# A change to a kernel

A Trainium2 kernel in Tile for eight cores. Each change is traced through the code before it is run; then its result is given, and at the end why.

## The inputs

From the reference program:

~~~python
kernel_name = 'mk_vit_tower_d1_tok_img4096_r4_5c1ca8'
~~~

The reference program's inputs, by name, type and shape, before any split over the cores:

~~~text
x: bfloat16 [64, 128, 64, 2]
L0_tok_log_dt: bfloat16 [128, 2]
L0_tok_Lambda: bfloat16 [64, 2]
L0_attn_Wq: bfloat16 [1024, 1024]
L0_attn_Wk: bfloat16 [1024, 256]
L0_attn_Wv: bfloat16 [1024, 256]
L0_attn_Wo: bfloat16 [1024, 1024]
L0_ffn_A: bfloat16 [8, 16, 1024]
L0_ffn_B: bfloat16 [8, 1024, 16]
L0_ffn_Wr: bfloat16 [8, 1024]
L0_ffn_br: bfloat16 [8]
~~~

## The kernel

This version passes the check below.

~~~python
import contextlib
import math
import ml_dtypes
import numpy as np
import concourse.bass as bass
from concourse import mybir
from concourse.libnrt import (
    CoreAddress,
    get_dma_mask_from_physical,
    logical_to_physical_core_id,
)
BF = mybir.dt.bfloat16
F32 = mybir.dt.float32
ALU = mybir.AluOpType
ACTF = mybir.ActivationFunctionType
AX = mybir.AxisListType
ENG = mybir.EngineType
GROUPS = [list(range(8))]
H_L = 16
NB1 = 16
NB2 = 16
NA = 4
J_B1, J_B2, J_A, J_DEN, J_NUM = 0, 16, 32, 36, 37
NJ = 38
MAGIC = float(1.5 * 2 ** 23)
EPS_LN = 1e-5
EPS_REC = 1e-7
def input_shard_spec():
    return {
        "x": (None, ("core_a", "core_b", "hbm"), None, None),
        "L0_tok_log_dt": (("core_a", "core_b", "hbm"), None),
    }
def _consts():
    p = np.arange(128)
    ident = np.eye(128, dtype=np.float32)
    rot = np.zeros((128, 128), np.float32)
    for d in range(128):
        if d % 32 < 16:
            rot[d + 16, d] = -1.0
        else:
            rot[d - 16, d] = 1.0
    t = np.arange(128, dtype=np.float32)
    inv = (1.0 / 500000.0 ** (np.arange(0, 32, 2, dtype=np.float32) / 32)).astype(np.float32)
    fr = t[None, :] * inv[p % 16][:, None]
    cos, sin = np.cos(fr), np.sin(fr)
    mt = np.zeros((128, NJ), np.float32)
    mt[:, J_B1:J_B1 + 16] = 16 * np.arange(16)
    mt[:, J_B2:J_B2 + 16] = np.arange(16)
    mt[:, J_A:J_A + 4] = 256 * np.arange(4)
    mt[:, J_DEN] = 1024
    mt[:, J_NUM] = 1
    ph = np.zeros((128, 2, NJ), np.float32)
    ph[:, 0, :] = 0.25
    ph[:, 1, :] = 0.0
    re = p < 64
    ph[:, 0, J_B2:J_B2 + 16] = np.where(re, 0.25, 0.5)[:, None]
    ph[:, 1, J_B2:J_B2 + 16] = np.where(re, 0.5, 0.75)[:, None]
    f32 = np.concatenate([ident, cos, sin], axis=1).astype(np.float32)
    small = np.concatenate([mt, ph.reshape(128, -1)], axis=1).astype(np.float32)
    b16 = np.concatenate([ident, rot, -rot, np.ones((128, 128), np.float32)], axis=1)
    return f32, small, b16.astype(ml_dtypes.bfloat16)
def _plan(arm):
    rank = arm.logical % 8
    base = arm.logical - rank
    me = arm.pa.phys
    phys = [logical_to_physical_core_id(base + r, arm.node_id_4) for r in range(8)]
    can = [0xFFFF if r == rank else get_dma_mask_from_physical(me, phys[r]) for r in range(8)]
    near = [r for r in range(8) if can[r] == 0xFFFF]
    far = [r for r in range(8) if can[r] != 0xFFFF]
    assert len(near) == len(far) == 4
    assert all(can[r] == can[far[0]] and can[r].bit_count() == 8 for r in far)
    mask = {r: can[r] if r in far else 0xFFFF ^ can[far[0]] for r in range(8)}
    i = near.index(rank)
    order = [r for j in range(4) for r in (near[(i + 1 + j) % 4], far[(i + j) % 4])]
    return rank, phys, mask, order
def kernel(tc, ins, outs):
    with contextlib.ExitStack() as stk:
        _body(tc, ins, outs, stk.enter_context)
def _body(tc, ins, outs, enter):
    nc = tc.nc
    out = outs[0]
    x, log_dt, lam = ins["x"], ins["L0_tok_log_dt"], ins["L0_tok_Lambda"]
    wq_d, wk_d, wv_d, wo_d = (ins["L0_attn_W" + c] for c in "qkvo")
    a_d, b_d, wr_d, br_d = (ins["L0_ffn_" + c] for c in ("A", "B", "Wr", "br"))
    cf_np, cs_np, cb_np = _consts()
    cf_d = nc.inline_tensor(cf_np, name="cf32")
    cs_d = nc.inline_tensor(cs_np, name="cs32")
    cb_d = nc.inline_tensor(cb_np, name="cb16")
    V, S, G, T = nc.vector, nc.scalar, nc.gpsimd, nc.tensor
    def bc(ap, axis, shape):
        return ap.unsqueeze(axis).to_broadcast(shape)
    sb = enter(tc.sbuf_pool(name="sb", bufs=1))
    tkc = tc.sbuf_pool(name="tk", bufs=1)
    tk = tkc.__enter__()
    pac = tc.sbuf_pool(name="pa", bufs=1)
    pa = pac.__enter__()
    ps = enter(tc.psum_pool(name="ps", bufs=2))
    ps4 = enter(tc.psum_pool(name="ps4", bufs=4))
    def bank(tag="acc", dt=F32, n=512):
        return (ps4 if tag == "S" else ps).tile([128, n], dt, name=tag, tag=tag)
    gat = nc.dram_tensor("gat", [7, 4, 128, 1024], BF)
    ph2c = tc.sbuf_pool(name="ph2", bufs=1, side="right")
    ph2 = ph2c.__enter__()
    recv = [ph2.tile([128, 8, 9, 4, H_L], BF, name=f"recv{i}") for i in range(2)]
    ccc = tc.collective(replica_groups=GROUPS, shared_outs=[recv[0][:], recv[1][:]], sems=2)
    cc = ccc.__enter__()
    cf = sb.tile([128, cf_np.shape[1]], F32, name="cf")
    cb = sb.tile([128, 512], BF, name="cb")
    xin = pa.tile([128, 8, 64, 2], BF, name="xin")
    ldt = pa.tile([128, H_L, 2], BF, name="ldt")
    lamt = sb.tile([128, 2], BF, name="lamt")
    wq = tk.tile([128, 8, 1024], BF, name="wq")
    wkv = ph2.tile([128, 8, 512], BF, name="wkv")
    wo = sb.tile([128, 8, 1024], BF, name="wo")
    anat = tk.tile([128, 1024], BF, name="anat")
    wrnat = sb.tile([8, 1024], BF, name="wrnat")
    bnat = tk.tile([128, 8, 8, 16], BF, name="bnat")
    brt = sb.tile([128, 8], BF, name="brt")
    cs = sb.tile([128, 3 * NJ], F32, name="cs")
    nc.sync.dma_start(out=ldt[:].rearrange("p h v -> p (h v)"), in_=log_dt[:, :].flatten().partition_broadcast(128))
    nc.gpsimd.dma_start(out=lamt[0:64, :], in_=lam[:, :])
    nc.gpsimd.dma_start(out=lamt[64:128, :], in_=lam[:, :])
    nc.sync.dma_start(out=cs[:], in_=cs_d[:, :])
    xr = x[:, :, :, :].rearrange("(i c) h n v -> (c h) i (n v)", i=8)
    nc.sync.dma_start(out=cb[:], in_=cb_d[:, :])
    nc.sync.dma_start(out=xin[:].rearrange("p i n v -> p i (n v)"), in_=xr)
    wr_ = lambda w: w[:, :].rearrange("(a b p) n -> p b a n", a=4, b=2, p=128)
    nc.sync.dma_start(out=anat[:], in_=a_d[:, :, :].rearrange("h r d -> (h r) d"))
    nc.sync.dma_start(out=wrnat[:], in_=wr_d[:, :])
    wo_r = wo_d[:, :].rearrange("(j p) n -> p j n", p=128)
    for i in range(2):
        nc.sync.dma_start(out=wo[:, 4 * i:4 * i + 4], in_=wo_r[:, 4 * i:4 * i + 4])
    for b in range(2):
        nc.sync.dma_start(out=wkv[:, 4 * b:4 * b + 4, 0:256], in_=wr_(wk_d)[:, b])
        nc.sync.dma_start(out=wkv[:, 4 * b:4 * b + 4, 256:512], in_=wr_(wv_d)[:, b])
    for b in range(2):
        nc.sync.dma_start(out=wq[:, 4 * b:4 * b + 4, :], in_=wr_(wq_d)[:, b])
    nc.sync.dma_start(out=brt[:], in_=br_d[:].partition_broadcast(128))
    nc.sync.dma_start(out=cf[:], in_=cf_d[:, :])
    for oc in range(8):
        nc.sync.dma_start(out=bnat[:, oc], in_=b_d[:, 128 * oc:128 * oc + 128, :].rearrange("h p r -> p h r"))
    ident32 = cf[:, 0:128]
    cos = cf[:, 128:256]
    sin = cf[:, 256:384]
    mt = cs[:, 0:NJ]
    ph = cs[:, NJ:3 * NJ].rearrange("p (v j) -> p v j", v=2)
    ident = cb[:, 0:128]
    rotT = cb[:, 128:256]
    nrotT = cb[:, 256:384]
    ones = cb[:, 384:512]
    dt_ = sb.tile([128, H_L, 2], F32, name="dt_")
    table6 = lambda: S.add_instruction(mybir.InstLoadActFuncSet(
        act_func_set_id=6, name=nc.get_next_instruction_name(), engine=ENG.Activation))
    acts = tc.manual_schedule(engines={ENG.Activation})
    acts.__enter__()
    table6()
    S.activation(dt_[:], ldt[:], ACTF.Exp)
    lamf = sb.tile([128, 2], F32, name="lamf")
    V.tensor_copy(lamf[:], lamt[:])
    gt0 = sb.tile([128, 1], F32, name="gt0")
    V.tensor_scalar(gt0[:], lamf[:, 0:1], 0.0, None, ALU.is_gt)
    sgn = sb.tile([128, 1], F32, name="sgn")
    V.tensor_scalar(sgn[:], gt0[:], -2.0, 1.0, ALU.mult, ALU.add)
    pm = sb.tile([128, 1], F32, name="pm")
    V.tensor_scalar(pm[:], gt0[:], 1023.0, None, ALU.mult)
    mts = sb.tile([128, NJ], F32, name="mts")
    V.tensor_copy(mts[:, 0:J_A], mt[:, 0:J_A])
    V.tensor_scalar(mts[:, J_A:J_A + 4], mt[:, J_A:J_A + 4], pm[:], None, ALU.subtract)
    V.tensor_scalar(mts[:, J_DEN:], mt[:, J_DEN:], sgn[:], None, ALU.mult)
    dl = sb.tile([128, 2, H_L], F32, name="dl")
    V.tensor_scalar(dl[:, 1], dt_[:, :, 1], lamf[:, 1:2], float(1 / (2 * math.pi)), ALU.mult, ALU.mult)
    V.tensor_scalar(dl[:, 0], dt_[:, :, 0], lamf[:, 0:1], None, ALU.mult)
    argr = pa.tile([128, NJ, H_L], F32, name="argr")
    u = pa.tile([128, NJ, H_L], F32, name="u")
    mag = pa.tile([128, NJ, H_L], F32, name="mag")
    V.tensor_tensor(argr[:], bc(mts[:], 2, [128, NJ, H_L]), bc(dl[:, 0], 1, [128, NJ, H_L]), ALU.mult)
    S.activation(mag[:], argr[:], ACTF.Exp)
    V.tensor_tensor(u[:], bc(mts[:], 2, [128, NJ, H_L]), bc(dl[:, 1], 1, [128, NJ, H_L]), ALU.mult)
    uu = pa.tile([128, 2, NJ, H_L], F32, name="uu")
    for v in range(2):
        V.tensor_tensor(uu[:, v], u[:], bc(ph[:, v], 2, [128, NJ, H_L]), ALU.add)
    rnd = pa.tile([128, 2, NJ, H_L], F32, name="rnd")
    V.tensor_scalar(rnd[:], uu[:], MAGIC, MAGIC, ALU.add, ALU.subtract)
    V.tensor_tensor(uu[:], uu[:], rnd[:], ALU.subtract)
    sn = pa.tile([128, 2, NJ, H_L], F32, name="sn")
    epst = sb.tile([128, 1], F32, name="epst")
    V.memset(epst[:], EPS_LN)
    warm = sb.tile([128, 1], F32, name="warm")
    S.activation(warm[:], epst[:], ACTF.Sin)
    S.activation(sn[:], uu[:], ACTF.Sin, scale=6.283185)
    table6()
    S.activation(warm[:], epst[:], ACTF.Ln)
    acts.__exit__(None, None, None)
    ec = sb.tile([128, 2, 6, H_L], F32, name="ec")
    for v in range(2):
        V.tensor_tensor(ec[:, v], sn[:, v, J_A:], mag[:, J_A:], ALU.mult)
    tb = sb.tile([128, 2, 32, H_L], BF, name="tb")
    for v in range(2):
        V.tensor_tensor(tb[:, v], sn[:, v, 0:32], mag[:, 0:32], ALU.mult)
    sm = lambda n: sb.tile([128, H_L], F32, name=n)
    dr, nr = sm("dr"), sm("nr")
    G.tensor_scalar(dr[:], ec[:, 0, 4], -1.0, None, ALU.add)
    G.tensor_scalar(nr[:], ec[:, 0, 5], -1.0, None, ALU.add)
    di, ni = ec[:, 1, 4], ec[:, 1, 5]
    lr, li = lamf[:, 0:1], lamf[:, 1:2]
    xr_, xi_, t1, t2 = sm("xr_"), sm("xi_"), sm("t1"), sm("t2")
    G.tensor_scalar(t1[:], di, li, None, ALU.mult)
    G.tensor_scalar(t2[:], di, lr, None, ALU.mult)
    V.scalar_tensor_tensor(xr_[:], dr[:], lr, t1[:], ALU.mult, ALU.subtract)
    V.scalar_tensor_tensor(xi_[:], dr[:], li, t2[:], ALU.mult, ALU.add)
    m2, m3 = sm("m2"), sm("m3")
    G.tensor_tensor(m2[:], xr_[:], xr_[:], ALU.mult)
    G.tensor_tensor(m3[:], xi_[:], xi_[:], ALU.mult)
    V.scalar_tensor_tensor(m2[:], m2[:], EPS_REC, m3[:], ALU.add, ALU.add)
    q = sm("q")
    V.reciprocal(q[:], m2[:])
    G.tensor_tensor(xr_[:], xr_[:], q[:], ALU.mult)
    G.tensor_tensor(xi_[:], xi_[:], q[:], ALU.mult)
    cr, ci = sm("cr"), sm("ci")
    G.tensor_tensor(t1[:], nr[:], xr_[:], ALU.mult)
    G.tensor_tensor(t2[:], ni, xi_[:], ALU.mult)
    G.tensor_tensor(m2[:], ni, xr_[:], ALU.mult)
    G.tensor_tensor(m3[:], nr[:], xi_[:], ALU.mult)
    G.tensor_tensor(cr[:], t1[:], t2[:], ALU.add)
    G.tensor_tensor(ci[:], m2[:], m3[:], ALU.subtract)
    sa = [128, NA, H_L]
    da = sb.tile([128, 2, NA + 1, H_L], F32, name="da")
    tq = sb.tile([128, 2, NA, H_L], F32, name="tq")
    G.tensor_tensor(da[:, 0, 0:4], ec[:, 0, 0:4], bc(cr[:], 1, sa), ALU.mult)
    G.tensor_tensor(tq[:, 0], ec[:, 1, 0:4], bc(ci[:], 1, sa), ALU.mult)
    G.tensor_tensor(da[:, 1, 0:4], ec[:, 1, 0:4], bc(cr[:], 1, sa), ALU.mult)
    G.tensor_tensor(tq[:, 1], ec[:, 0, 0:4], bc(ci[:], 1, sa), ALU.mult)
    G.tensor_tensor(da[:, 0, 0:4], da[:, 0, 0:4], tq[:, 0], ALU.subtract)
    G.tensor_tensor(da[:, 1, 0:4], da[:, 1, 0:4], tq[:, 1], ALU.add)
    G.tensor_tensor(tq[:, :, 0:2], da[:, :, 0:2], da[:, :, 2:4], ALU.add)
    G.tensor_tensor(da[:, :, 4], tq[:, :, 0], tq[:, :, 1], ALU.add)
    G.tensor_scalar(da[:, :, 4], da[:, :, 4], -1.0 / 1024, None, ALU.mult)
    y = sb.tile([128, 2, NA + 1, H_L], BF, name="y")
    G.tensor_copy(y[0:64, 0], da[0:64, 0])
    G.tensor_copy(y[64:128, 0], da[64:128, 1])
    G.tensor_scalar(y[0:64, 1], da[0:64, 1], -1.0, None, ALU.mult)
    G.tensor_copy(y[64:128, 1], da[64:128, 0])
    ftab = tk.tile([128, NB1, NB2, H_L], BF, name="ftab")
    ftmp = pa.tile([128, NB1, NB2, H_L], BF, name="ftmp")
    fs = [128, NB1, NB2, H_L]
    V.tensor_tensor(ftab[:], bc(tb[:, 0, 0:16], 2, fs), bc(tb[:, 0, 16:32], 1, fs), ALU.mult)
    V.tensor_tensor(ftmp[:], bc(tb[:, 1, 0:16], 2, fs), bc(tb[:, 1, 16:32], 1, fs), ALU.mult)
    V.tensor_tensor(ftab[:], ftab[:], ftmp[:], ALU.add)
    fsum = sb.tile([128, 2, 2, H_L], F32, name="fsum")
    V.tensor_reduce(fsum[:], tb[:].rearrange("p v (f b) h -> p v f h b", f=2), AX.X, ALU.add)
    fbar = sb.tile([128, H_L], BF, name="fbar")
    G.tensor_tensor(fsum[:, :, 0], fsum[:, :, 0], fsum[:, :, 1], ALU.mult)
    G.tensor_tensor(fbar[:], fsum[:, 0, 0], fsum[:, 1, 0], ALU.add)
    x12 = tk.tile([128, 2, 2, 8, 4, H_L], BF, name="x12")
    for v in range(2):
        for sh in range(2):
            pt = bank(("acc", "pv")[sh])
            for i in range(4):
                for d in range(2):
                    T.matmul(pt[64 * d:64 * d + 64, 128 * i:128 * i + 128], lhsT=xin[:, 4 * sh + i, :, v], rhs=ident,
                             start=True, stop=True)
            S.copy(x12[:, v, :, 4 * sh:4 * sh + 4].rearrange("p f s c h -> p s f (c h)"),
                   pt[:].rearrange("p (s f e) -> p s f e", s=4, f=2))
    g = tk.tile([128, 2, NA + 1, 32, H_L], BF, name="g")
    gt = tk.tile([128, NA + 1, 32, H_L], BF, name="gt")
    gs = [128, NA + 1, 32, H_L]
    pac.__exit__(None, None, None)
    pbc = tc.sbuf_pool(name="pb", bufs=1)
    pb = pbc.__enter__()
    send = [pb.tile([128, 8, 9, 4, H_L], BF, name=f"send{i}") for i in range(2)]
    for hf in range(2):
        for v, o in ((0, g[:, hf]), (1, gt[:])):
            V.tensor_tensor(o, bc(x12[:, v, hf].rearrange("p s c h -> p (s c) h"), 1, gs), bc(y[:, v], 2, gs), ALU.mult)
        V.tensor_tensor(g[:, hf], g[:, hf], gt[:], ALU.add)
        for h in range(H_L):
            pt = bank("S")[:, 0:288]
            T.matmul(pt, lhsT=fbar[:, h:h + 1].to_broadcast([128, 128]), rhs=bc(g[:, hf, 4, :, h], 1, [128, 9, 32]),
                     start=True, stop=False, skip_group_check=True)
            for b in range(2):
                T.matmul(pt[:, 128 * b:128 * b + 128], lhsT=ftab[:, 8 * b:8 * b + 8, :, h].rearrange("p x y -> p (x y)"),
                         rhs=g[:, hf, 0:4, :, h], start=False, stop=(b == 1), skip_group_check=True)
            o = send[hf][:, :, :, :, h].rearrange("p s k c -> p k s c")
            i_ = pt.rearrange("p (k s c) -> p k s c", k=9, s=8)
            if hf == 0 or h % 2 == 0:
                S.copy(o, i_)
            else:
                V.tensor_copy(o, i_)
        for arm in tc.SwitchCoreId([ENG.Pool], n=128):
            rank, phys, mask, order = _plan(arm)
            for r in order:
                ca = CoreAddress.from_physical(phys[r])
                cc.remote_dma(recv[hf][:, rank], send[hf][:, r], remote_sem=cc.sems[hf], pid=ca.pnc, routing_id=ca.rid,
                              dma_engine_mask=mask[r])
    wqp = ph2.tile([128, 8, 2, 4, 128], BF, name="wqp")
    for gh in range(2):
        src = wq[:].rearrange("p k (gh g r d) -> p gh k g r d", gh=2, g=4, r=4)[:, gh]
        for r in range(4):
            G.tensor_copy(wqp[:, :, gh, r, :].rearrange("p k (g d) -> p k g d", g=4), src[:, :, :, r, :])
    NL = 137
    act = sb.tile([128, 8, NL], BF, name="act")
    G.memset(act[:, :, 136:137], 1.0)
    l0 = lambda k: (k % 4) * 256 + (k // 4) * 128
    for k in range(8):
        pt = bank("pv", BF, 1024)
        T.transpose(pt[:, 0:128], anat[:, l0(k):l0(k) + 128], ident)
        T.transpose(pt[:, 128:136], wrnat[:, l0(k):l0(k) + 128], ident[0:8, 0:8])
        S.copy(act[:, k, 0:136], pt[:, 0:136])
    rsa = sb.tile([128, 136], F32, name="rsa")
    pt = bank()
    for k in range(8):
        T.matmul(pt[:, 0:136], lhsT=ones, rhs=act[:, k, 0:136], start=(k == 0), stop=(k == 7))
    S.copy(rsa[:], pt[:, 0:136])
    woa = sb.tile([128, 8, NL], BF, name="woa")
    for j in range(8):
        pt = bank("acc", BF, 1024)
        for k in range(8):
            T.transpose(pt[:, 128 * k:128 * k + 128], wo[:, j, l0(k):l0(k) + 128], ident)
        wot = tk.tile([128, 8, 128], BF, name="wot", bufs=2)
        S.copy(wot[:].rearrange("p k n -> p (k n)"), pt[:])
        pw = bank("pv")
        for k in range(8):
            T.matmul(pw[:, 0:NL], lhsT=wot[:, k], rhs=act[:, k], start=(k == 0), stop=(k == 7))
        S.copy(woa[:, j], pw[:, 0:NL])
    b2 = sb.tile([128, 1024], BF, name="b2")
    pt = bank("acc", BF, 1024)
    for oc in range(8):
        T.transpose(pt[:, 128 * oc:128 * oc + 128], bnat[:, oc].rearrange("p h r -> p (h r)"), ident)
    S.mul(b2[:], pt[:], 16.0)
    hT = sb.tile([128, 9, 8, 128], BF, name="hT")
    pbc.__exit__(None, None, None)
    tkc.__exit__(None, None, None)
    wk2 = enter(tc.sbuf_pool(name="wk2", bufs=2, reuse_waits="tile"))
    wk1 = enter(tc.sbuf_pool(name="wk1", bufs=1, reuse_waits="tile"))
    rstd = sb.tile([128, 8], F32, name="rstd")
    ksc = sb.tile([128, 2, 2, 4], F32, name="ksc")
    nmu = sb.tile([128, 8], F32, name="nmu")
    var = sb.tile([128, 8], F32, name="var")
    csr = ph2.tile([128, 2, 8, 128], BF, name="csr")
    vt = sb.tile([128, 2, 2, 4, 4, 33], BF, name="vt")
    G.memset(vt[:].rearrange("p f g c j e -> p (f g c j) e")[:, :, 32:33], 1.0)
    def receive(hf):
        c4 = slice(4 * hf, 4 * hf + 4)
        cc.wait_inc(cc.sems[hf], 64, acquire=[recv[hf][:]])
        for r in range(8):
            o, i_ = hT[:, :, c4, 16 * r:16 * r + 16], recv[hf][:, r]
            if hf == 0 and r % 3 == 2:
                S.copy(o, i_)
            else:
                V.tensor_copy(o, i_)
    sqs = {}
    def stats_a(hf):
        c4 = slice(4 * hf, 4 * hf + 4)
        sq = sqs[hf] = ph2.tile([128, 8, 4, 128], BF, name="sq", tag="sq")
        for e in range(4):
            o, i_ = (t.rearrange("p k c t -> p k (c t)") for t in (sq[:, 2 * e:2 * e + 2], hT[:, 2 * e:2 * e + 2, c4, :]))
            if hf == 0 and e % 2 == 0:
                S.activation(o, i_, ACTF.Square)
            else:
                V.tensor_tensor(o, i_, i_, ALU.mult)
    def stats_b(hf):
        c4 = slice(4 * hf, 4 * hf + 4)
        sq = sqs[hf]
        st = bank("pv")
        for c in range(4):
            for k in range(8):
                T.matmul(st[:, 2 * c:2 * c + 1], lhsT=sq[:, k, c, :], rhs=ones[:, 0:1], start=(k == 0), stop=(k == 7))
            T.matmul(st[:, 2 * c + 1:2 * c + 2], lhsT=hT[:, 8, 4 * hf + c, :], rhs=ident[:, 0:1], start=True, stop=True)
        stv = st[:, 0:8].rearrange("p (c v) -> p c v", v=2)
        S.activation(var[:, c4], stv[:, :, 0], ACTF.Ln, scale=1.0 / 1024, bias=epst[:])
        S.activation(rstd[:, c4], var[:, c4], ACTF.Exp, scale=-0.5)
        V.tensor_copy(nmu[:, c4], stv[:, :, 1])
        for gh in range(2):
            V.tensor_scalar(ksc[:, hf, gh], rstd[:, c4], float(32 ** -0.5), None, ALU.mult)
    def stats_c(hf):
        c4 = slice(4 * hf, 4 * hf + 4)
        rr = bank("pv")
        for c in range(4):
            T.matmul(rr[:, 128 * c:128 * c + 128], lhsT=rstd[:, 4 * hf + c:4 * hf + c + 1].to_broadcast([128, 128]),
                     rhs=ident32, start=True, stop=True)
        rv = rr[:].rearrange("p (c t) -> p c t", c=4)
        for v, tab in ((0, cos), (1, sin)):
            V.tensor_tensor(csr[:, v, c4], rv, bc(tab, 1, [128, 4, 128]), ALU.mult)
    def proj(hf):
        c4 = slice(4 * hf, 4 * hf + 4)
        rhs = lambda k: recv[hf][:, :, k].rearrange("p r c t -> p c r t")
        Q1 = wk2.tile([128, 2, 4, 4, 128], BF, name="Q1", tag="Q1")
        Q2 = wk2.tile([128, 2, 4, 4, 128], BF, name="Q2", tag="Q2")
        K1 = wk2.tile([128, 2, 4, 128], BF, name="K1", tag="K1")
        K2 = wk2.tile([128, 2, 4, 128], BF, name="K2", tag="K2")
        QK[hf] = (Q1, Q2, K1, K2)
        def kproj(gh):
            pt = bank()
            for k in range(8):
                T.matmul(pt[:].rearrange("p (c r t) -> p c r t", c=4, r=8), lhsT=wkv[:, k, 128 * gh:128 * gh + 128], rhs=rhs(k), start=(k == 0), stop=(k == 7))
            kc = ph2.tile([128, 4, 128], BF, name="kc", tag="kc", bufs=2)
            ks = ph2.tile([128, 4, 128], BF, name="ks", tag="ks", bufs=2)
            pv = pt[:].rearrange("p (c t) -> p c t", c=4)
            V.tensor_tensor(kc[:], pv, bc(cos, 1, [128, 4, 128]), ALU.mult)
            V.tensor_tensor(ks[:], pv, bc(sin, 1, [128, 4, 128]), ALU.mult)
            return kc, ks
        def krot(gh, kc, ks):
            pr = bank("pv")
            T.matmul(pr[:], lhsT=rotT, rhs=ks[:].rearrange("p c t -> p (c t)"), start=True, stop=True)
            V.tensor_tensor(K1[:, gh].rearrange("p c t -> p (c t)"), pr[:], kc[:].rearrange("p c t -> p (c t)"), ALU.add)
        def krot2(gh):
            p2 = bank("pv")
            T.matmul(p2[:], lhsT=nrotT, rhs=K1[:, gh].rearrange("p c t -> p (c t)"), start=True, stop=True)
            S.copy(K2[:, gh].rearrange("p c t -> p (c t)"), p2[:])
        def qproj(gh, r):
            pt = bank()
            for k in range(8):
                T.matmul(pt[:].rearrange("p (c r t) -> p c r t", c=4, r=8), lhsT=wqp[:, k, gh, r, :], rhs=rhs(k), start=(k == 0), stop=(k == 7))
            qb = ph2.tile([128, 4, 128], BF, name="qb", tag="qb", bufs=4)
            S.copy(qb[:].rearrange("p c t -> p (c t)"), pt[:])
            return gh, r, qb
        def qrope(gh, r, qb):
            V.tensor_tensor(Q1[:, gh, :, r, :], qb[:], csr[:, 0, c4], ALU.mult)
            V.tensor_tensor(Q2[:, gh, :, r, :], qb[:], csr[:, 1, c4], ALU.mult)
        def vproj(c):
            pt = bank()
            for k in range(8):
                T.matmul(pt[:, 0:256], lhsT=hT[:, k, c, :], rhs=wkv[:, k, 256:512], start=(k == 0), stop=(k == 7))
            S.activation(vt[:, c // 4, :, c % 4, :, 0:32], pt[:, 0:256].rearrange("p (g j d) -> p g j d", g=2, j=4), ACTF.Copy, scale=rstd[:, c:c + 1])
        k0 = kproj(0)
        yield
        k1 = kproj(1)
        krot(0, *k0)
        yield
        q0 = qproj(0, 0)
        krot(1, *k1)
        krot2(0)
        stats_b(hf)
        yield
        q1 = qproj(0, 1)
        krot2(1)
        stats_c(hf)
        qrope(*q0)
        qrope(*q1)
        yield
        for r in range(2, 4):
            qrope(*qproj(0, r))
            yield
        vproj(4 * hf)
        vproj(4 * hf + 1)
        yield
        for r in range(2):
            qrope(*qproj(1, r))
            yield
        vproj(4 * hf + 2)
        vproj(4 * hf + 3)
        yield
        for r in range(2, 4):
            qrope(*qproj(1, r))
            yield
    QK = {}
    recs = sb.tile([128, 8, 32], F32, name="recs")
    ctxT = wk1.tile([128, 2, 2, 4, 4, 128], BF, name="ctxT")
    def scores(c, gh):
        Q1, Q2, K1, K2 = QK[c // 4]
        sp = [bank("S") for _ in range(4)]
        for Kt, Qt, first in ((K1, Q1, True), (K2, Q2, False)):
            for gp in range(4):
                pr = slice(32 * gp, 32 * gp + 32)
                T.matmul(sp[gp][:], lhsT=Kt[pr, gh, c % 4, :],
                         rhs=Qt[pr, gh, c % 4].rearrange("p r t -> p (r t)"), start=first, stop=not first)
        pts = []
        for gp in range(4):
            pT = wk2.tile([128, 512], BF, name="pT", tag="pT", bufs=8)
            S.activation(pT[:], sp[gp][:], ACTF.Exp, scale=ksc[:, c // 4, gh, c % 4:c % 4 + 1])
            v_ = pT[:].rearrange("p (r t) -> p r t", r=4)
            G.affine_select(v_, v_, pattern=[[0, 4], [1, 128]], compare_op=ALU.is_ge, fill=0.0, base=0, channel_multiplier=-1)
            pts.append(pT)
        return pts
    def pvmul(c, gh, pts, ctx):
        for i in range(2):
            cp = bank("pv")
            cv = cp[:, 0:264].rearrange("p (j e) -> p j e", j=8)
            for j in range(8):
                T.matmul(cv[:, j], lhsT=pts[2 * i + j // 4][:, 128 * (j % 4):128 * (j % 4) + 128],
                         rhs=vt[:, c // 4, gh, c % 4, 2 * i + j // 4, :], start=True, stop=True)
            h0 = 16 * gh + 8 * i
            rec = recs[:, c, h0:h0 + 8]
            V.reciprocal(rec, cv[:, :, 32])
            V.tensor_tensor(ctx[:, 256 * i:256 * i + 256].rearrange("p (j d) -> p j d", j=8), cv[:, :, 0:32],
                            bc(rec, 2, [128, 8, 32]), ALU.mult)
    def ctx_out(c, gh, ctx):
        pt = bank("pv", BF, 1024)
        for j in range(4):
            T.transpose(pt[:, 128 * j:128 * j + 128], ctx[:, 128 * j:128 * j + 128], ident)
        S.copy(ctxT[:, c // 4, gh, c % 4].rearrange("p j t -> p (j t)"), pt[:, 0:512])
    def attn(cs, filler, plan, cover):
        prev = done = None
        for c in cs:
            for gh in range(2):
                ctx = wk2.tile([128, 512], BF, name="ctx", tag="ctx", bufs=3)
                pre, post = plan[2 * (c % 4) + gh]
                pts = scores(c, gh)
                for _ in range(pre):
                    next(filler, None)
                if done is not None:
                    ctx_out(done[0], done[1], done[3])
                if prev is not None:
                    pvmul(*prev)
                for _ in range(post):
                    next(filler, None)
                done, prev = prev, (c, gh, pts, ctx)
        for _ in filler:
            pass
        ctx_out(done[0], done[1], done[3])
        pvmul(*prev)
        cover()
        ctx_out(prev[0], prev[1], prev[3])
    def fallback(hf, tag):
        Q1, Q2, K1, K2 = (t[:].rearrange("p g c r t -> p (g c) r t") if len(t.shape) == 5 else
                          t[:].rearrange("p g c t -> p (g c) t") for t in QK[hf])
        vh = vt[:, hf].rearrange("p g c j e -> p (g c) j e")
        kh = ksc[:, hf].rearrange("p g c -> p (g c)")
        oh = ctxT[:, hf].rearrange("p g c j t -> p (g c) (j t)")
        with tc.For_i(0, 8, 1) as it:
            at = bass.ds(it, 1)
            kb = bank(tag)
            kcol = wk1.tile([128, 1], F32, name="kcol", tag="kcol")
            V.tensor_copy(kcol[:], kh[:, at])
            T.matmul(kb[:, 0:128], lhsT=kcol[:].to_broadcast([128, 128]), rhs=ident32, start=True, stop=True)
            kr = wk1.tile([128, 128], F32, name="kr", tag="kr")
            V.tensor_copy(kr[:], kb[:, 0:128])
            ctx = wk2.tile([128, 512], BF, name="ctx", tag="ctx", bufs=3)
            st = []
            for t, w in ((Q1, 512), (Q2, 512), (K1, 128), (K2, 128), (vh, 132)):
                x_ = wk1.tile([128, w], BF, name=f"fx{len(st)}", tag=f"fx{len(st)}")
                src = t[:, at].rearrange("p o r t -> p (o r t)") if w != 128 else t[:, at].rearrange("p o t -> p (o t)")
                V.tensor_copy(x_[:], src)
                st.append(x_)
            q1, q2, k1, k2, vs = st
            for gp in range(4):
                pr = slice(32 * gp, 32 * gp + 32)
                sp = bank(tag)
                for r in range(4):
                    for Kt, Qt, first in ((k1, q1, True), (k2, q2, False)):
                        T.matmul(sp[:, 128 * r:128 * r + 128], lhsT=Qt[pr, 128 * r:128 * r + 128], rhs=Kt[pr, :],
                                 start=first, stop=not first)
                ss = wk1.tile([128, 4, 128], F32, name="fs", tag="fs")
                V.tensor_tensor(ss[:], sp[:].rearrange("p (r t) -> p r t", r=4), bc(kr[:], 1, [128, 4, 128]), ALU.mult)
                G.affine_select(ss[:], ss[:], pattern=[[0, 4], [-1, 128]], compare_op=ALU.is_ge, fill=-3.0e38, base=0, channel_multiplier=1)
                nm = wk1.tile([128, 4], F32, name="fm", tag="fm")
                V.tensor_reduce(nm[:], ss[:], AX.X, ALU.max)
                V.tensor_tensor(ss[:], ss[:], bc(nm[:], 2, [128, 4, 128]), ALU.subtract)
                pb_ = wk1.tile([128, 512], BF, name="fp", tag="fp")
                S.activation(pb_[:], ss[:].rearrange("p r t -> p (r t)"), ACTF.Exp)
                pt = bank(tag, BF, 1024)
                for r in range(4):
                    T.transpose(pt[:, 128 * r:128 * r + 128], pb_[:, 128 * r:128 * r + 128], ident)
                pq = wk1.tile([128, 512], BF, name="fq", tag="fq")
                S.copy(pq[:], pt[:, 0:512])
                cp = bank(tag)
                cv = cp[:, 0:132].rearrange("p (j e) -> p j e", j=4)
                for r in range(4):
                    T.matmul(cv[:, r], lhsT=pq[:, 128 * r:128 * r + 128], rhs=vs[:, 33 * gp:33 * gp + 33],
                             start=True, stop=True)
                rec = wk1.tile([128, 4], F32, name="fr", tag="fr")
                V.reciprocal(rec[:], cv[:, :, 32])
                V.tensor_tensor(ctx[:, 128 * gp:128 * gp + 128].rearrange("p (j d) -> p j d", j=4), cv[:, :, 0:32],
                                bc(rec[:], 2, [128, 4, 32]), ALU.mult)
            pt = bank(tag, BF, 1024)
            for j in range(4):
                T.transpose(pt[:, 128 * j:128 * j + 128], ctx[:, 128 * j:128 * j + 128], ident)
            S.copy(oh[:, at, :].rearrange("p o t -> p (o t)"), pt[:, 0:512])
    def guard(hf, tag):
        rv = recs[:, 4 * hf:4 * hf + 4, :].rearrange("p c h -> p (c h)")
        lim = wk1.tile([128, 2], F32, name="lim", tag="lim")
        V.tensor_reduce(lim[:, 0:1], rv, AX.X, ALU.min)
        V.tensor_reduce(lim[:, 1:2], rv, AX.X, ALU.max)
        V.tensor_scalar(lim[:, 0:1], lim[:, 0:1], 1e-30, None, ALU.is_ge)
        V.tensor_scalar(lim[:, 1:2], lim[:, 1:2], 1e25, None, ALU.is_le)
        ok = wk1.tile([128, 1], BF, name="ok", tag="ok")
        V.tensor_tensor(ok[:], lim[:, 0:1], lim[:, 1:2], ALU.mult)
        pt = bank(tag)
        T.matmul(pt[0:1, 0:1], lhsT=ok[:], rhs=ones[:, 0:1], start=True, stop=True)
        cnt = wk1.tile([1, 1], mybir.dt.int32, name="cnt", tag="cnt")
        V.tensor_copy(cnt[:], pt[0:1, 0:1])
        n = nc.values_load(cnt[0:1, 0:1], min_val=0, max_val=128)
        with tc.If(n < 128):
            fallback(hf, tag)
    def resid(c):
        late = c >= 4
        po = [bank("S" if late else "acc") for _ in range(2)]
        pl = bank("acc" if late else "pv")
        for k in range(8):
            lh = hT[:, k, c, :]
            o = l0(k)
            T.matmul(po[o // 512][:, o % 512:o % 512 + 128], lhsT=lh, rhs=ident, start=(k in (0, 2)), stop=False, skip_group_check=True)
            T.matmul(pl[:, 0:NL], lhsT=lh, rhs=act[:, k], start=(k == 0), stop=False)
        outs_[c] = (po, pl)
    def wproj(c, js):
        po, pl = outs_[c]
        lh = lambda j: ctxT[:, c // 4, j // 4, c % 4, j % 4]
        for j in js:
            T.matmul(pl[:, 0:NL], lhsT=lh(j), rhs=woa[:, j], start=False, stop=(j == 7))
        for n in range(2):
            for j in js:
                T.matmul(po[n][:], lhsT=lh(j), rhs=wo[:, j, 512 * n:512 * n + 512], start=False, stop=(j == 7), skip_group_check=True)
    outs_ = {}
    los = {}
    def ffn_a(c):
        po, pl = outs_[c]
        sm_ = lambda n, w=1: wk2.tile([128, w], F32, name=n, tag=n)
        ss, s1 = sm_("ss"), sm_("s1")
        for n, acc in ((0, ss), (1, s1)):
            junk = wk2.tile([128, 512], BF, name="junk", tag="junk")
            S.activation(junk[:], po[n][:], ACTF.Square, accum_out=acc[:])
        mu_, v_, rs_, m2_ = sm_("mu_"), sm_("v_"), sm_("rs_"), sm_("m2_")
        V.tensor_scalar(mu_[:], pl[:, 136:137], -1.0 / 1024, None, ALU.mult)
        lc = wk2.tile([128, 136], F32, name="lc", tag="lc")
        V.scalar_tensor_tensor(lc[:], rsa[:], mu_[:], pl[:, 0:136], ALU.mult, ALU.add)
        V.tensor_tensor(m2_[:], mu_[:], mu_[:], ALU.mult)
        V.tensor_tensor(m2_[:], epst[:], m2_[:], ALU.subtract)
        V.tensor_tensor(v_[:], ss[:], s1[:], ALU.add)
        S.activation(v_[:], v_[:], ACTF.Ln, scale=1.0 / 1024, bias=m2_[:])
        S.activation(rs_[:], v_[:], ACTF.Exp, scale=-0.5)
        lg, nm = sm_("lg", 8), sm_("nm")
        V.scalar_tensor_tensor(lg[:], lc[:, 128:136], rs_[:], brt[:], ALU.mult, ALU.add)
        V.tensor_reduce(nm[:], lg[:], AX.X, ALU.max, negate=True)
        ex, es = sm_("ex", 8), sm_("es")
        S.activation(ex[:], lg[:], ACTF.Exp, bias=nm[:], accum_out=es[:])
        V.reciprocal(es[:], es[:])
        V.tensor_scalar(ex[:], ex[:], es[:], rs_[:], ALU.mult, ALU.mult)
        lo = wk2.tile([128, 8, 16], BF, name="lo", tag="lo")
        V.tensor_tensor(lo[:], lc[:, 0:128].rearrange("p (h r) -> p h r", h=8), bc(ex[:], 2, [128, 8, 16]), ALU.mult)
        los[c] = lo
    def ffn_b(c):
        po, lo = outs_[c][0], los[c]
        sm_ = lambda n, w=1: wk2.tile([128, w], F32, name=n, tag=n)
        pt = bank("pv", BF, 1024)
        T.transpose(pt[:, 0:128], lo[:].rearrange("p h r -> p (h r)"), ident)
        loT = wk2.tile([128, 128], BF, name="loT", tag="loT")
        V.tensor_copy(loT[:], pt[:, 0:128])
        for n in range(2):
            T.matmul(po[n][:], lhsT=loT[:], rhs=b2[:, 512 * n:512 * n + 512], start=False, stop=True, skip_group_check=True)
        ob = wk2.tile([128, 1024], BF, name="ob", tag="ob", bufs=3)
        cc, land = gc
        dst = lambda r: gat[r, c] if c < 4 else land[:, c - 4, r]
        got = gat[:, c] if c < 4 else land[:, c - 4]
        got3 = got.rearrange("r t d -> t r d") if c < 4 else got
        nb = sm_("nb")
        V.tensor_scalar(nb[:], nmu[:, c:c + 1], -1.0, None, ALU.mult)
        S.activation(ob[:, 0:512], po[0][:], ACTF.Identity, bias=nb[:])
        V.tensor_scalar(ob[:, 512:1024], po[1][:], nmu[:, c:c + 1], None, ALU.subtract)
        for arm in tc.SwitchCoreId([ENG.Pool, ENG.SP], n=128):
            rank = arm.logical % 8
            me = arm.pa.phys
            phys = lambda r: logical_to_physical_core_id(arm.logical - rank + r, arm.node_id_4)
            if rank:
                ca = CoreAddress.from_physical(phys(0))
                cc.remote_dma(dst(rank - 1), ob[:], remote_sem=cc.sems[c], pid=ca.pnc, routing_id=ca.rid,
                              dma_engine_mask=get_dma_mask_from_physical(me, phys(0)))
            else:
                tot = sum(get_dma_mask_from_physical(phys(r), me).bit_count() for r in range(1, 8))
                nc.sync.dma_start(out=out[c, :, :], in_=ob[:])
                cc.wait_inc(cc.sems[c], tot, acquire=[got])
                nc.sync.dma_start(out=out[:, :, :].rearrange("(r c) t d -> t r c d", r=8)[:, 1:8, c], in_=got3)
    ms = lambda: tc.manual_schedule(engines={ENG.PE, ENG.Activation, ENG.DVE})
    gc = []
    def outputs(cs):
        for c in cs:
            if c != cs[0]:
                ffn_b(c - 1)
                resid(c)
            yield
            wproj(c, range(8))
            ffn_a(c)
            yield
    with ms():
        receive(0)
        stats_a(0)
        for i, _ in enumerate(proj(0)):
            if i == 7:
                receive(1)
                stats_a(1)
        attn(range(4), proj(1), [(2, 0)] * 4 + [(1, 0)] * 4, lambda: resid(0))
        guard(0, "S")
    ccc.__exit__(None, None, None)
    ph2c.__exit__(None, None, None)
    landp = enter(tc.sbuf_pool(name="landp", bufs=1, side="right"))
    land = landp.tile([128, 4, 7, 1024], BF, name="land")
    cc2 = enter(tc.collective(replica_groups=GROUPS, shared_outs=[gat[:, :, :, :], land[:]], sems=8))
    cc2.wait_entry_barrier(synchronizes=[gat[:, :, :, :], land[:]])
    gc += [cc2, land]
    with ms():
        attn(range(4, 8), outputs(range(4)), [(2, 0), (0, 0)] + [(0, 2), (0, 0)] * 3, lambda: (ffn_b(3), resid(4), resid(5)))
        guard(1, "pv")
    with ms():
        for c in range(4, 8):
            if c > 5:
                resid(c)
            wproj(c, range(8))
            if c > 4:
                ffn_b(c - 1)
            ffn_a(c)
        ffn_b(7)
~~~

## The check

Each version is built for the chip and then run in the instruction-level simulator with its race detector on. The run must end, and the outputs must be finite and agree with the reference within bounds. A version can fail by a data race, a semaphore race, a deadlock, NaN or inf, wrong values, a read of memory that it has not written, or a refusal by the build. The simulator fills memory that was never written with NaN and refuses most reads of bytes that still belong to an earlier tile. Tile gives a tile its slot at its first write; tiles of one tag take their slots in the order in which the code first writes them, while other ready work may be reordered; a deadlock over slots is found when the kernel is built.

## Change 1, to the kernel above

~~~diff
--- before.py
+++ after.py
@@ -95,10 +95,11 @@
     pac = tc.sbuf_pool(name="pa", bufs=1)
     pa = pac.__enter__()
     ps = enter(tc.psum_pool(name="ps", bufs=2))
-    ps4 = enter(tc.psum_pool(name="ps4", bufs=4))
+    ps2 = enter(tc.psum_pool(name="ps2", bufs=2))
     def bank(tag="acc", dt=F32, n=512):
-        return (ps4 if tag == "S" else ps).tile([128, n], dt, name=tag, tag=tag)
-    gat = nc.dram_tensor("gat", [7, 4, 128, 1024], BF)
+        return ps.tile([128, n], dt, name=tag, tag=tag)
+    def bank2():
+        return ps2.tile([128, 2, 512], F32, name="S", tag="S")
     ph2c = tc.sbuf_pool(name="ph2", bufs=1, side="right")
     ph2 = ph2c.__enter__()
     recv = [ph2.tile([128, 8, 9, 4, H_L], BF, name=f"recv{i}") for i in range(2)]
@@ -273,7 +274,9 @@
             V.tensor_tensor(o, bc(x12[:, v, hf].rearrange("p s c h -> p (s c) h"), 1, gs), bc(y[:, v], 2, gs), ALU.mult)
         V.tensor_tensor(g[:, hf], g[:, hf], gt[:], ALU.add)
         for h in range(H_L):
-            pt = bank("S")[:, 0:288]
+            if h % 2 == 0:
+                pt2 = bank2()
+            pt = pt2[:, h % 2, 0:288]
             T.matmul(pt, lhsT=fbar[:, h:h + 1].to_broadcast([128, 128]), rhs=bc(g[:, hf, 4, :, h], 1, [128, 9, 32]),
                      start=True, stop=False, skip_group_check=True)
             for b in range(2):
@@ -329,8 +332,9 @@
     hT = sb.tile([128, 9, 8, 128], BF, name="hT")
     pbc.__exit__(None, None, None)
     tkc.__exit__(None, None, None)
-    wk2 = enter(tc.sbuf_pool(name="wk2", bufs=2, reuse_waits="tile"))
-    wk1 = enter(tc.sbuf_pool(name="wk1", bufs=1, reuse_waits="tile"))
+    wo2 = enter(tc.sbuf_pool(name="wo2", bufs=2, reuse_waits="tile"))
+    atc = [tc.sbuf_pool(name=n, bufs=b, reuse_waits="tile", side="right") for n, b in (("wk2", 2), ("wk1", 1))]
+    wk2, wk1 = (p.__enter__() for p in atc)
     rstd = sb.tile([128, 8], F32, name="rstd")
     ksc = sb.tile([128, 2, 2, 4], F32, name="ksc")
     nmu = sb.tile([128, 8], F32, name="nmu")
@@ -454,62 +458,63 @@
             yield
     QK = {}
     recs = sb.tile([128, 8, 32], F32, name="recs")
-    ctxT = wk1.tile([128, 2, 2, 4, 4, 128], BF, name="ctxT")
+    ctxT = wo2.tile([128, 2, 2, 4, 4, 128], BF, name="ctxT", bufs=1)
     def scores(c, gh):
         Q1, Q2, K1, K2 = QK[c // 4]
-        sp = [bank("S") for _ in range(4)]
+        sp = [bank2(), bank2()]
         for Kt, Qt, first in ((K1, Q1, True), (K2, Q2, False)):
             for gp in range(4):
                 pr = slice(32 * gp, 32 * gp + 32)
-                T.matmul(sp[gp][:], lhsT=Kt[pr, gh, c % 4, :],
+                T.matmul(sp[gp // 2][:, gp % 2], lhsT=Kt[pr, gh, c % 4, :],
                          rhs=Qt[pr, gh, c % 4].rearrange("p r t -> p (r t)"), start=first, stop=not first)
         pts = []
-        for gp in range(4):
-            pT = wk2.tile([128, 512], BF, name="pT", tag="pT", bufs=8)
-            S.activation(pT[:], sp[gp][:], ACTF.Exp, scale=ksc[:, c // 4, gh, c % 4:c % 4 + 1])
-            v_ = pT[:].rearrange("p (r t) -> p r t", r=4)
-            G.affine_select(v_, v_, pattern=[[0, 4], [1, 128]], compare_op=ALU.is_ge, fill=0.0, base=0, channel_multiplier=-1)
+        for i in range(2):
+            pT = wk2.tile([128, 2, 512], BF, name="pT", tag="pT", bufs=4)
+            S.activation(pT[:], sp[i][:], ACTF.Exp, scale=ksc[:, c // 4, gh, c % 4:c % 4 + 1])
+            v_ = pT[:].rearrange("p g (r t) -> p (g r) t", r=4)
+            G.affine_select(v_, v_, pattern=[[0, 8], [1, 128]], compare_op=ALU.is_ge, fill=0.0, base=0, channel_multiplier=-1)
             pts.append(pT)
         return pts
-    def pvmul(c, gh, pts, ctx):
-        for i in range(2):
-            cp = bank("pv")
-            cv = cp[:, 0:264].rearrange("p (j e) -> p j e", j=8)
-            for j in range(8):
-                T.matmul(cv[:, j], lhsT=pts[2 * i + j // 4][:, 128 * (j % 4):128 * (j % 4) + 128],
-                         rhs=vt[:, c // 4, gh, c % 4, 2 * i + j // 4, :], start=True, stop=True)
-            h0 = 16 * gh + 8 * i
-            rec = recs[:, c, h0:h0 + 8]
-            V.reciprocal(rec, cv[:, :, 32])
-            V.tensor_tensor(ctx[:, 256 * i:256 * i + 256].rearrange("p (j d) -> p j d", j=8), cv[:, :, 0:32],
-                            bc(rec, 2, [128, 8, 32]), ALU.mult)
+    def pvmul(c, gh, pts, ctx, i, tag):
+        cp = bank(tag)
+        cv = cp[:, 0:264].rearrange("p (j e) -> p j e", j=8)
+        for j in range(8):
+            T.matmul(cv[:, j], lhsT=pts[i][:, j // 4, 128 * (j % 4):128 * (j % 4) + 128],
+                     rhs=vt[:, c // 4, gh, c % 4, 2 * i + j // 4, :], start=True, stop=True)
+        h0 = 16 * gh + 8 * i
+        rec = recs[:, c, h0:h0 + 8]
+        V.reciprocal(rec, cv[:, :, 32])
+        V.tensor_tensor(ctx[:, 256 * i:256 * i + 256].rearrange("p (j d) -> p j d", j=8), cv[:, :, 0:32],
+                        bc(rec, 2, [128, 8, 32]), ALU.mult)
     def ctx_out(c, gh, ctx):
         pt = bank("pv", BF, 1024)
         for j in range(4):
             T.transpose(pt[:, 128 * j:128 * j + 128], ctx[:, 128 * j:128 * j + 128], ident)
-        S.copy(ctxT[:, c // 4, gh, c % 4].rearrange("p j t -> p (j t)"), pt[:, 0:512])
-    def attn(cs, filler, plan, cover):
+        V.tensor_copy(ctxT[:, c // 4, gh, c % 4].rearrange("p j t -> p (j t)"), pt[:, 0:512])
+    def attn(cs, filler, cover, tag, after=lambda: None):
         prev = done = None
         for c in cs:
             for gh in range(2):
                 ctx = wk2.tile([128, 512], BF, name="ctx", tag="ctx", bufs=3)
-                pre, post = plan[2 * (c % 4) + gh]
                 pts = scores(c, gh)
-                for _ in range(pre):
-                    next(filler, None)
                 if done is not None:
                     ctx_out(done[0], done[1], done[3])
+                next(filler, None)
                 if prev is not None:
-                    pvmul(*prev)
-                for _ in range(post):
+                    pvmul(*prev, 0, "pv")
+                if c % 4 < 2:
                     next(filler, None)
+                if prev is not None:
+                    pvmul(*prev, 1, tag)
                 done, prev = prev, (c, gh, pts, ctx)
         for _ in filler:
             pass
         ctx_out(done[0], done[1], done[3])
-        pvmul(*prev)
+        pvmul(*prev, 0, "pv")
+        pvmul(*prev, 1, tag)
         cover()
         ctx_out(prev[0], prev[1], prev[3])
+        after()
     def fallback(hf, tag):
         Q1, Q2, K1, K2 = (t[:].rearrange("p g c r t -> p (g c) r t") if len(t.shape) == 5 else
                           t[:].rearrange("p g c t -> p (g c) t") for t in QK[hf])
@@ -565,7 +570,7 @@
             for j in range(4):
                 T.transpose(pt[:, 128 * j:128 * j + 128], ctx[:, 128 * j:128 * j + 128], ident)
             S.copy(oh[:, at, :].rearrange("p o t -> p (o t)"), pt[:, 0:512])
-    def guard(hf, tag):
+    def guard(hf, tag="pv"):
         rv = recs[:, 4 * hf:4 * hf + 4, :].rearrange("p c h -> p (c h)")
         lim = wk1.tile([128, 2], F32, name="lim", tag="lim")
         V.tensor_reduce(lim[:, 0:1], rv, AX.X, ALU.min)
@@ -582,35 +587,38 @@
         with tc.If(n < 128):
             fallback(hf, tag)
     def resid(c):
-        late = c >= 4
-        po = [bank("S" if late else "acc") for _ in range(2)]
-        pl = bank("acc" if late else "pv")
+        if c % 3 == 2:
+            po = [bank("acc")[:] for _ in range(2)]
+        else:
+            t = bank2()
+            po = [t[:, 0], t[:, 1]]
+        pl = bank("pv")
         for k in range(8):
             lh = hT[:, k, c, :]
             o = l0(k)
             T.matmul(po[o // 512][:, o % 512:o % 512 + 128], lhsT=lh, rhs=ident, start=(k in (0, 2)), stop=False, skip_group_check=True)
             T.matmul(pl[:, 0:NL], lhsT=lh, rhs=act[:, k], start=(k == 0), stop=False)
         outs_[c] = (po, pl)
-    def wproj(c, js):
+    def wproj(c):
         po, pl = outs_[c]
         lh = lambda j: ctxT[:, c // 4, j // 4, c % 4, j % 4]
-        for j in js:
+        for j in range(8):
             T.matmul(pl[:, 0:NL], lhsT=lh(j), rhs=woa[:, j], start=False, stop=(j == 7))
         for n in range(2):
-            for j in js:
-                T.matmul(po[n][:], lhsT=lh(j), rhs=wo[:, j, 512 * n:512 * n + 512], start=False, stop=(j == 7), skip_group_check=True)
+            for j in range(8):
+                T.matmul(po[n], lhsT=lh(j), rhs=wo[:, j, 512 * n:512 * n + 512], start=False, stop=(j == 7), skip_group_check=True)
     outs_ = {}
     los = {}
     def ffn_a(c):
         po, pl = outs_[c]
-        sm_ = lambda n, w=1: wk2.tile([128, w], F32, name=n, tag=n)
+        sm_ = lambda n, w=1: wo2.tile([128, w], F32, name=n, tag=n)
         ss, s1 = sm_("ss"), sm_("s1")
         for n, acc in ((0, ss), (1, s1)):
-            junk = wk2.tile([128, 512], BF, name="junk", tag="junk")
-            S.activation(junk[:], po[n][:], ACTF.Square, accum_out=acc[:])
+            junk = wo2.tile([128, 512], BF, name="junk", tag="junk")
+            S.activation(junk[:], po[n], ACTF.Square, accum_out=acc[:])
         mu_, v_, rs_, m2_ = sm_("mu_"), sm_("v_"), sm_("rs_"), sm_("m2_")
         V.tensor_scalar(mu_[:], pl[:, 136:137], -1.0 / 1024, None, ALU.mult)
-        lc = wk2.tile([128, 136], F32, name="lc", tag="lc")
+        lc = wo2.tile([128, 136], F32, name="lc", tag="lc")
         V.scalar_tensor_tensor(lc[:], rsa[:], mu_[:], pl[:, 0:136], ALU.mult, ALU.add)
         V.tensor_tensor(m2_[:], mu_[:], mu_[:], ALU.mult)
         V.tensor_tensor(m2_[:], epst[:], m2_[:], ALU.subtract)
@@ -624,51 +632,43 @@
         S.activation(ex[:], lg[:], ACTF.Exp, bias=nm[:], accum_out=es[:])
         V.reciprocal(es[:], es[:])
         V.tensor_scalar(ex[:], ex[:], es[:], rs_[:], ALU.mult, ALU.mult)
-        lo = wk2.tile([128, 8, 16], BF, name="lo", tag="lo")
+        lo = wo2.tile([128, 8, 16], BF, name="lo", tag="lo")
         V.tensor_tensor(lo[:], lc[:, 0:128].rearrange("p (h r) -> p h r", h=8), bc(ex[:], 2, [128, 8, 16]), ALU.mult)
         los[c] = lo
-    def ffn_b(c):
-        po, lo = outs_[c][0], los[c]
-        sm_ = lambda n, w=1: wk2.tile([128, w], F32, name=n, tag=n)
+    lots = {}
+    def ffn_t(c):
+        lo = los[c]
         pt = bank("pv", BF, 1024)
         T.transpose(pt[:, 0:128], lo[:].rearrange("p h r -> p (h r)"), ident)
-        loT = wk2.tile([128, 128], BF, name="loT", tag="loT")
+        loT = wo2.tile([128, 128], BF, name="loT", tag="loT")
         V.tensor_copy(loT[:], pt[:, 0:128])
+        lots[c] = loT
+    def ffn_b(c):
+        po, loT = outs_[c][0], lots[c]
+        sm_ = lambda n, w=1: wo2.tile([128, w], F32, name=n, tag=n)
         for n in range(2):
-            T.matmul(po[n][:], lhsT=loT[:], rhs=b2[:, 512 * n:512 * n + 512], start=False, stop=True, skip_group_check=True)
-        ob = wk2.tile([128, 1024], BF, name="ob", tag="ob", bufs=3)
+            T.matmul(po[n], lhsT=loT[:], rhs=b2[:, 512 * n:512 * n + 512], start=False, stop=True, skip_group_check=True)
+        ob = wo2.tile([128, 1024], BF, name="ob", tag="ob", bufs=3)
         cc, land = gc
-        dst = lambda r: gat[r, c] if c < 4 else land[:, c - 4, r]
-        got = gat[:, c] if c < 4 else land[:, c - 4]
-        got3 = got.rearrange("r t d -> t r d") if c < 4 else got
         nb = sm_("nb")
         V.tensor_scalar(nb[:], nmu[:, c:c + 1], -1.0, None, ALU.mult)
-        S.activation(ob[:, 0:512], po[0][:], ACTF.Identity, bias=nb[:])
-        V.tensor_scalar(ob[:, 512:1024], po[1][:], nmu[:, c:c + 1], None, ALU.subtract)
+        S.activation(ob[:, 0:512], po[0], ACTF.Identity, bias=nb[:])
+        V.tensor_scalar(ob[:, 512:1024], po[1], nmu[:, c:c + 1], None, ALU.subtract)
         for arm in tc.SwitchCoreId([ENG.Pool, ENG.SP], n=128):
             rank = arm.logical % 8
             me = arm.pa.phys
             phys = lambda r: logical_to_physical_core_id(arm.logical - rank + r, arm.node_id_4)
             if rank:
                 ca = CoreAddress.from_physical(phys(0))
-                cc.remote_dma(dst(rank - 1), ob[:], remote_sem=cc.sems[c], pid=ca.pnc, routing_id=ca.rid,
+                cc.remote_dma(land[:, c, rank - 1], ob[:], remote_sem=cc.sems[c], pid=ca.pnc, routing_id=ca.rid,
                               dma_engine_mask=get_dma_mask_from_physical(me, phys(0)))
             else:
                 tot = sum(get_dma_mask_from_physical(phys(r), me).bit_count() for r in range(1, 8))
                 nc.sync.dma_start(out=out[c, :, :], in_=ob[:])
-                cc.wait_inc(cc.sems[c], tot, acquire=[got])
-                nc.sync.dma_start(out=out[:, :, :].rearrange("(r c) t d -> t r c d", r=8)[:, 1:8, c], in_=got3)
+                cc.wait_inc(cc.sems[c], tot, acquire=[land[:, c]])
+                nc.sync.dma_start(out=out[:, :, :].rearrange("(r c) t d -> t r c d", r=8)[:, 1:8, c], in_=land[:, c])
     ms = lambda: tc.manual_schedule(engines={ENG.PE, ENG.Activation, ENG.DVE})
     gc = []
-    def outputs(cs):
-        for c in cs:
-            if c != cs[0]:
-                ffn_b(c - 1)
-                resid(c)
-            yield
-            wproj(c, range(8))
-            ffn_a(c)
-            yield
     with ms():
         receive(0)
         stats_a(0)
@@ -676,24 +676,30 @@
             if i == 7:
                 receive(1)
                 stats_a(1)
-        attn(range(4), proj(1), [(2, 0)] * 4 + [(1, 0)] * 4, lambda: resid(0))
-        guard(0, "S")
+        attn(range(4), proj(1), lambda: None, "pv")
+        guard(0)
+    with ms():
+        attn(range(4, 8), iter(()), lambda: resid(0), "acc", lambda: resid(1))
+        guard(1, "acc")
+    for p in atc[::-1]:
+        p.__exit__(None, None, None)
     ccc.__exit__(None, None, None)
     ph2c.__exit__(None, None, None)
     landp = enter(tc.sbuf_pool(name="landp", bufs=1, side="right"))
-    land = landp.tile([128, 4, 7, 1024], BF, name="land")
-    cc2 = enter(tc.collective(replica_groups=GROUPS, shared_outs=[gat[:, :, :, :], land[:]], sems=8))
-    cc2.wait_entry_barrier(synchronizes=[gat[:, :, :, :], land[:]])
+    land = landp.tile([128, 8, 7, 1024], BF, name="land")
+    cc2 = enter(tc.collective(replica_groups=GROUPS, shared_outs=[land[:]], sems=8))
+    cc2.wait_entry_barrier(synchronizes=[land[:]])
     gc += [cc2, land]
     with ms():
-        attn(range(4, 8), outputs(range(4)), [(2, 0), (0, 0)] + [(0, 2), (0, 0)] * 3, lambda: (ffn_b(3), resid(4), resid(5)))
-        guard(1, "pv")
-    with ms():
-        for c in range(4, 8):
-            if c > 5:
-                resid(c)
-            wproj(c, range(8))
-            if c > 4:
-                ffn_b(c - 1)
-            ffn_a(c)
+        wproj(0)
+        ffn_a(0)
+        for c in range(1, 8):
+            wproj(c)
+            ffn_t(c - 1)
+            if c < 7:
+                ffn_a(c)
+                resid(c + 1)
+            ffn_b(c - 1)
+        ffn_a(7)
+        ffn_t(7)
         ffn_b(7)
~~~

### Trace

1. Hunks, in order.
- PSUM pools: `ps4` (tag S, 4 one-bank slots) becomes `ps2` (tag S, 2 slots of `[128, 2, 512]` F32). `gat` goes.
- Mix loop: two heads share one S tile, `pt2[:, h % 2, 0:288]`.
- SBUF pools: `wo2` on the left; `wk2`, `wk1` move to the right above `ph2`.
- `ctxT` moves to `wo2`, bufs=1.
- `scores`: two S tiles, one exp per 1024 columns, `pT` `[128,2,512]`, bufs=4.
- `pvmul`: split by `i`, with a tag. `ctx_out` copies on DVE. `attn` has a new filler order and an `after`.
- `guard` tags: "pv", then "acc".
- `resid`: `po` is acc for c%3==2, else an S tile; `pl` is always pv.
- `ffn_b` is split into `ffn_t` and `ffn_b`; every chunk lands in `land`, now `[128,8,7,1024]`.
- Driver: both attentions first, pools closed, `cc2` entered, then eight output chunks.

2. PSUM space. `ps` has tags acc and pv with 2 slots of 2 KiB: 4 banks. `ps2` has 2 slots of 4 KiB: 4 banks. The total is 8, exactly PSUM. Each half of an S tile is a whole bank, so each matmul output stays in one bank.

3. Mix loop. h=0 makes `pt2` and uses bank 0; h=1 uses bank 1; h=2 makes a second tile; h=4 needs the first back, whose readers are the copies of h=0 and h=1, coded earlier. h=14,15 behave alike. Is `pt2` bound before use? h=0 is even, so yes, on both `hf` passes. Each bank gets one `start=True` over 288 columns and then accumulations on 0:256, so the `first_mm` of one head cannot clear the other head's bits: the zero region is one bank, per the Trainium skill's PSUM page.

4. SBUF during attention. Left, `sb`: cf 1536, cb 1024, wo 16384, wrnat 2048, hT 18432, vt 4224, act and woa 2208 each, b2 2048, tb 2048, recs 1024, the rest about 5.1 KB; 58272 in all with 32-byte padding. `wo2`: ctxT 16384, ob 6144, junk 2048, lc 1088, lo 512, loT 512, small tiles 704; 27392. Right, `ph2`: recv 18432, wkv 8192, wqp 16384, csr 4096, sq 8192, kc/ks 4096, qb 4096; 63488. `wk2`: Q1 and Q2 32768, K1 and K2 8192, pT 4*2048=8192, ctx 3072; 52224. `wk1` about 7648. The sum is 209024 against about 208 KiB (224 KiB less 16 KiB). That is tight, so compare with the old layout: old `pT` was 8*1024=8192, and the ffn tiles and `ctxT` merely change pools. The old concurrent sum is the same 209024, so no growth.

5. SBUF in the output phase. 58272 + 27392 + land 8*7*1024*2 = 114688 gives 200352, about 12 KB under the limit. Land spans old `ph2` and most of old `wk2`. Could a peer write it while this core still reads Q or K in the fallback? Both pools exit before `landp` is entered, and `cc2.wait_entry_barrier(synchronizes=[land[:]])` covers the whole tile before `ffn_b(0)` sends. Every earlier tile used afterwards (hT, act, woa, wo, cb, b2, nmu, rsa, brt, epst, ctxT) is in `sb` or `wo2`. Pool exits are wk1, wk2, ccc, ph2, the reverse of entry.

6. `scores`. Row tile gp writes `sp[gp // 2][:, gp % 2]`: gp 0..3 go to four distinct banks, so different row tiles never share a bank. K1 starts, K2 accumulates in the same bank. Exp reads two banks in one instruction, which the advanced-details page of the Trainium skill allows; output is 1024 bf16. `affine_select` is on SBUF, with pattern 8 by 128 matching `(g r) t`. GpSimd touches no PSUM.

7. `pvmul`. i=1, j=5: `pts[1][:, 1, 128:256]`, which is gp=3, r=1, against vt index 2+1=3. Right. ctx column is 256+160=416 = 128*3+32. Right.

8. `attn` by hand. Trip 0: scores, two fillers. Trip 1: scores, filler, pvmul(0) half 0, filler, half 1. Trip 2: ctx_out(0), whose ctx was finished in trip 1. Trip 7: ctx_out(5), pvmul(6). Tail: ctx_out(6), pvmul(7), ctx_out(7). Is pT bufs=4 enough? During trip n, 2 of n-1 and 2 of n are live; n-1 frees before scores(n+1). ctx has at most 2 live of 3. Fillers: 8 + 4 = 12 calls, and `proj` yields 12 times; the drain loop ends it.

9. Slots held across calls. Second tail: pvmul takes pv and acc; `resid(0)` takes an S tile (both freed by the last exps) and pv; ctx_out(7) takes the other pv and frees it through its DVE copy; `resid(1)` takes the second S and that pv. `guard(1, "acc")` and its fallback need acc, whose two slots are free. `guard(0)` uses pv with nothing held. Tile allocates from free slots, so a held `pl` does not block its sibling.

10. Output loop. `ffn_a(0)` frees pl0. c=1: wproj(1), `ffn_t(0)` takes pl0's slot, `ffn_a(1)` frees pl1, `resid(2)` takes acc twice and a pv, `ffn_b(0)` frees po0. c=2: `resid(3)` takes S slot of po0; `ffn_b(1)` frees po1. c=3: `resid(4)` takes po1's slot; `ffn_b(2)` frees acc. c=4: `resid(5)` acc. c=5: `resid(6)` needs po3's S slot, freed by `ffn_b(3)` in c=4. c=6: `resid(7)` needs po4's, freed in c=5. c=7: no resid; the tail finishes 7. Every wait points to code earlier in all three ordered queues, so no cycle appears.

11. Data order. `guard(0)` and `guard(1)` rewrite `ctxT` before any wproj. lo and loT have 2 slots; lo(c-1) is read by `ffn_t(c-1)` before `ffn_a(c+1)`. po is an AP in both branches, and its users drop `[:]`. `ffn_b` reads the po halves on ScalarE and VectorE in separate banks, hence no collision.

12. Sends. dst `land[:, c, rank - 1]` is [128,1024], as is `ob`; `land[:, c]` is [128,7,1024], matching the `out` view. Each `cc.sems[c]` is used once, with the total summed over the seven masks. No `gat` or `bank("S")` remains.

13. Weighing. No fault was met. The riskiest access is the remote write into `land` over the old Q/K memory; the pool exits and the entry barrier on all of `land` close it. The next risk is the unchanged but tight 209024-byte attention layout with pools on the other side. The forecast is a pass.

Verdict before the run: it passes the check (chance of passing: 86 in 100).

### Result

The version passed the check.

## Why change 1 passed

A near version deadlocked:

~~~text
concourse.bass_interp.DeadlockException: Deadlock detected!
Tile pv_4256 (needed by I-4243, BassTileConditionalBlock from kernel.py::586) is waiting for a slot of tag 'pv' (without tag= or offset=, a tile's tag is its name) of pool 'ps' (bufs=2); only 1 of that tag's slots is held (by pv_4195), but this control-flow block can't start until as many are free as its body uses.
If the tiles on a line above must be live at the same time, raise bufs= for their tag or give some of them another tag.
[cut]
~~~

From that version to this one:

~~~diff
--- before.py
+++ after.py
@@ -492,5 +492,5 @@
             T.transpose(pt[:, 128 * j:128 * j + 128], ctx[:, 128 * j:128 * j + 128], ident)
         V.tensor_copy(ctxT[:, c // 4, gh, c % 4].rearrange("p j t -> p (j t)"), pt[:, 0:512])
-    def attn(cs, filler, cover, tag):
+    def attn(cs, filler, cover, tag, after=lambda: None):
         prev = done = None
         for c in cs:
@@ -515,4 +515,5 @@
         cover()
         ctx_out(prev[0], prev[1], prev[3])
+        after()
     def fallback(hf, tag):
         Q1, Q2, K1, K2 = (t[:].rearrange("p g c r t -> p (g c) r t") if len(t.shape) == 5 else
@@ -679,6 +680,6 @@
         guard(0)
     with ms():
-        attn(range(4, 8), iter(()), lambda: (resid(0), resid(1)), "acc")
-        guard(1)
+        attn(range(4, 8), iter(()), lambda: resid(0), "acc", lambda: resid(1))
+        guard(1, "acc")
     for p in atc[::-1]:
         p.__exit__(None, None, None)
~~~

The most fragile place is the tail of the second `attn`. Tag `pv` has two slots. Each `resid` writes its `pl` into one, and that slot is freed only by `ffn_a`, which the code writes after the `guard`.

In the near version `resid(0)` and `resid(1)` both stood in `cover`, ahead of the last `ctx_out`, and `guard(1)` kept the default `tag="pv"`. Its `tc.If` then wrapped a `fallback` whose banks are all `pv`. The message states the rule: a control-flow block "can't start until as many are free as its body uses". It finds `pv_4256` waiting with one slot held, by `pv_4195`. That holder is likely a `pl`; the message does not name it further.

Two edits separate the versions, and the first answers the printed line. `guard(1, "acc")` moves the body to `acc`. Both `acc` slots are free then, because `resid(0)` and `resid(1)` put `po` in S tiles (0 % 3 and 1 % 3 are not 2) and `pvmul(*prev, 1, tag)` is done. `after()` places `resid(1)` behind the last `ctx_out`, which by the code's count needs the second `pv` slot while `pl` of chunk 0 holds the first; the printed lines report no wait of that `ctx_out`. Which edit alone would suffice was not run. A simulator pass settles nothing about the chip.

The trace in hindsight. The forecast was right. Step 9 decided it: it counts `pl` of chunk 0, the last `ctx_out` and `resid(1)` over two `pv` slots, and finds both `acc` slots free for the fallback. Its remark "a held `pl` does not block its sibling" holds for single tiles, as this run shows, but omits the block rule: a held slot can stop a whole `tc.If` body. The conclusion stands because the body uses `acc`. Recounts agree: 209024 and 200352 bytes, 12 filler calls against 12 yields, eight PSUM banks. The result settles the tight space sum and the output loop's slot chain for the build.

To carry over. When a change leaves PSUM tiles open across a `tc.If`, count the free slots of every tag its body uses, since the block can't start until as many are free as its body uses. Also check that tiles taken just before it, such as the last `ctx_out`'s, still find a slot.
